# A change to a kernel

A Trainium2 kernel in raw Bass for eight cores. Each change is traced through the code before it is run; then its result is given, and at the end why.

## The inputs

From the reference program:

~~~python
kernel_name = 'mk_seq_postln_d1_jaxref_2048_bb01e1'
def setup_inputs(seed: int = 0):
    np.random.seed(seed)
    _w = jnp.asarray
    def _L0_attn_setup():
        import jax, jax.numpy as jnp
        import numpy as np
        D_MODEL = 2048
        N_HEADS = 16
        HEAD_DIM = D_MODEL // N_HEADS
        WINDOW = 256
        G = 16
        LN_EPS = 1e-05
        def _sparse_mask(T, dtype=jnp.float32):
            i = jnp.arange(T)[:, None]
            j = jnp.arange(T)[None, :]
            band = (j <= i) & (j >= i - WINDOW + 1)
            neg = jnp.array(-jnp.inf, dtype)
            mask = jnp.full((G + T, G + T), neg, dtype)
            mask = mask.at[:G, :].set(0.0)
            mask = mask.at[:, :G].set(0.0)
            mask = mask.at[G:, G:].set(jnp.where(band, jnp.array(0.0, dtype), neg))
            return mask
        key = jax.random.key(seed)
        ks = jax.random.split(key, 6)
        B, T, D = (2, 2048, D_MODEL)
        s = 1.0 / np.sqrt(D)
        return {'x': jax.random.normal(ks[0], (B, T, D), jnp.float32), 'global_tokens': jax.random.normal(ks[1], (1, G, D), jnp.float32) * 0.02, 'ln_scale': jnp.ones((D,), jnp.float32), 'ln_bias': jnp.zeros((D,), jnp.float32), 'Wq': jax.random.normal(ks[2], (D, D), jnp.float32) * s, 'Wk': jax.random.normal(ks[3], (D, D), jnp.float32) * s, 'Wv': jax.random.normal(ks[4], (D, D), jnp.float32) * s, 'Wo': jax.random.normal(ks[5], (D, D), jnp.float32) * s}
    _L0_attn_in = _L0_attn_setup()
    def _L0_ffn_setup():
        import jax, jax.numpy as jnp
        import numpy as np
        DIM = 2048
        HID = 5632
        ZERO_POINT = 128.0
        def _qlinear(x, wq, scale):
            W = (wq.astype(jnp.float32) - ZERO_POINT) * scale[:, None]
            return jnp.einsum('bsd,hd->bsh', x, W)
        key = jax.random.key(seed)
        ks = jax.random.split(key, 7)
        B, S = (4, 2048)
        sg = jax.random.uniform(ks[1], (HID,)) * (0.02 / np.sqrt(DIM)) + 0.0001
        su = jax.random.uniform(ks[3], (HID,)) * (0.02 / np.sqrt(DIM)) + 0.0001
        sd = jax.random.uniform(ks[5], (DIM,)) * (0.02 / np.sqrt(HID)) + 0.0001
        return {'x': jax.random.normal(ks[0], (B, S, DIM), dtype=jnp.float32), 'wq_gate': jax.random.randint(ks[2], (HID, DIM), 0, 256, dtype=jnp.int32), 's_gate': sg, 'wq_up': jax.random.randint(ks[4], (HID, DIM), 0, 256, dtype=jnp.int32), 's_up': su, 'wq_down': jax.random.randint(ks[6], (DIM, HID), 0, 256, dtype=jnp.int32), 's_down': sd}
    _L0_ffn_in = _L0_ffn_setup()
    _d = {
        "L0_attn_x": _L0_attn_in["x"],
        "L0_attn_global_tokens": _L0_attn_in["global_tokens"],
        "L0_attn_ln_scale": _L0_attn_in["ln_scale"],
        "L0_attn_ln_bias": _L0_attn_in["ln_bias"],
        "L0_attn_Wq": _L0_attn_in["Wq"],
        "L0_attn_Wk": _L0_attn_in["Wk"],
        "L0_attn_Wv": _L0_attn_in["Wv"],
        "L0_attn_Wo": _L0_attn_in["Wo"],
        "L0_ffn_wq_gate": _L0_ffn_in["wq_gate"],
        "L0_ffn_s_gate": _L0_ffn_in["s_gate"],
        "L0_ffn_wq_up": _L0_ffn_in["wq_up"],
        "L0_ffn_s_up": _L0_ffn_in["s_up"],
        "L0_ffn_wq_down": _L0_ffn_in["wq_down"],
        "L0_ffn_s_down": _L0_ffn_in["s_down"],
    }
    _x0 = _d["L0_attn_x"]
    _d["L0_attn_x"] = jax.random.normal(jax.random.fold_in(jax.random.key(seed), 1), (8, 2048, 2048), dtype=_x0.dtype)
    del _x0
    return _d
~~~

## The kernel

This version passes the check below. Parts that the changes do not touch are left out, as marked.

~~~python
import numpy as np
import ml_dtypes
import concourse.bass as bass
import concourse.mybir as mybir
from concourse.bass_utils import run_bass_kernel_spmd
F32 = mybir.dt.float32
BF16 = mybir.dt.bfloat16
I32 = mybir.dt.int32
I16 = mybir.dt.int16
AX = mybir.AxisListType
AF = mybir.ActivationFunctionType
ALU = mybir.AluOpType
bfdt = ml_dtypes.bfloat16
D = 2048
T = 2048
NH = 16
HD = 128
G = 16
HID = 5632
NHB = HID // 128
NCK = NHB // 4
WIN = 256
NT = T // 128
NB = T // 512
ND = D // 128
EPS = 1e-5
QSCALE = float(HD) ** -0.5
NEG = -1.0e30
KB = 1024
SW = 400
class Sem:
    def __init__(self, nc, name):
        self.g = nc.semaphore(name)
        self.h = self.g.__enter__()
        self.n = 0
    @property
    def tok(self):
        return (self, self.n)
class Queues:
    def __init__(self, done):
        self.done = done
        self.q = {w: [] for w in ("pe", "dve", "act", "sp", "pool")}
        self.seen = {}
    def _need(self, who, toks):
        need = []
        for tk in toks:
            if tk is not None and tk[1] > self.seen.get((who, tk[0]), 0):
                self.seen[(who, tk[0])] = tk[1]
                need.append(tk)
        return need
    def op(self, who, fn, *toks, inc=True):
        need = self._need(who, toks)
        sem = self.done[who] if inc else None
        if sem is not None:
            sem.n += 1
        self.q[who].append((need, fn, sem, 1))
        return (sem, sem.n) if sem is not None else None
    def dma(self, who, sem, out, in_, *toks):
        need = self._need(who, toks)
        sem.n += 16
        self.q[who].append((need, lambda e: e.dma_start(out=out, in_=in_), sem, 16))
        return (sem, sem.n)
    def wait(self, who, *toks):
        self.q[who].append((self._need(who, toks), None, None, 0))
    def emit(self, blk):
        for who, put in (("pe", blk.tensor), ("dve", blk.vector), ("act", blk.scalar),
                         ("sp", blk.sync), ("pool", blk.gpsimd)):
            def body(e, items=self.q[who]):
                for need, fn, sem, k in items:
                    for s, n in need:
                        e.wait_ge(s.h, n)
                    if fn is not None:
                        ins = fn(e)
                        if sem is not None:
                            ins.then_inc(sem.h, k)
            put(body)
def build_nc():
    nc = bass.Bass("TRN2", target_bir_lowering=False)
    x_in = nc.dram_tensor("x", [T, D], F32, kind="ExternalInput").ap()
    g_in = nc.dram_tensor("g", [128, ND * G], F32, kind="ExternalInput").ap()
    lnw_in = nc.dram_tensor("lnw", [128, ND], F32, kind="ExternalInput").ap()
    lnb_in = nc.dram_tensor("lnb", [128, ND], F32, kind="ExternalInput").ap()
    wq_in = nc.dram_tensor("wq", [NH, 128, D], F32, kind="ExternalInput").ap()
    wk_in = nc.dram_tensor("wk", [NH, 128, D], F32, kind="ExternalInput").ap()
    wv_in = nc.dram_tensor("wv", [NH // 2, 128, ND * 256], F32, kind="ExternalInput").ap()
    wo_in = nc.dram_tensor("wo", [4, 128, ND * 512], F32, kind="ExternalInput").ap()
    wg_in = nc.dram_tensor("wg", [NHB, 128, D], I32, kind="ExternalInput").ap()
    wu_in = nc.dram_tensor("wu", [NHB, 128, D], I32, kind="ExternalInput").ap()
    wd_in = nc.dram_tensor("wd", [4, NCK, 128, 2048], I32, kind="ExternalInput").ap()
    sg_in = nc.dram_tensor("sgv", [128, NHB], F32, kind="ExternalInput").ap()
    su_in = nc.dram_tensor("suv", [128, NHB], F32, kind="ExternalInput").ap()
    sd_in = nc.dram_tensor("sdv", [128, D], F32, kind="ExternalInput").ap()
    id_in = nc.dram_tensor("ident", [128, 128], BF16, kind="ExternalInput").ap()
    mk_in = nc.dram_tensor("mask", [128, 256], F32, kind="ExternalInput").ap()
    ms_in = nc.dram_tensor("msplit", [128, 256], BF16, kind="ExternalInput").ap()
    out_dram = nc.dram_tensor("out", [T, D], F32, kind="ExternalOutput").ap()
    r2_dram = nc.dram_tensor("r2sp", [T, D], F32, kind="Internal").ap()
    ao_dram = nc.dram_tensor("aosp", [NH, 128, T], BF16, kind="Internal").ap()
    v2_dram = nc.dram_tensor("v2sp", [4, 8, 128, 512], F32, kind="Internal").ap()
    def sems(name, n):
        return [Sem(nc, "%s%d" % (name, i)) for i in range(n)]
    s_c = sems("s_c", 5)
    s_g = Sem(nc, "s_g")
    s_sd = Sem(nc, "s_sd")
# ... lines 105 to 115 left out
    s_v2l = sems("s_v2l", 2)
    s_r2l = sems("s_r2l", 2)
    s_r2b = sems("s_r2b", 8)
    s_out = sems("s_out", 2)
    Q = Queues({"pe": Sem(nc, "s_pe"), "dve": Sem(nc, "s_dve"), "act": Sem(nc, "s_act"),
                "sp": None, "pool": Sem(nc, "s_pool")})
    op, dma = Q.op, Q.dma
    from contextlib import ExitStack
    outer = ExitStack()
    def sba(name, cols, dt):
        return outer.enter_context(nc.sbuf_tensor(name, [128, cols], dt))
    ident = sba("identt", 128, BF16)
    lnw = sba("lnwt", ND, F32)
    lnb = sba("lnbt", ND, F32)
    sgt = sba("sgtt", NHB, F32)
    sut = sba("sutt", NHB, F32)
    epsv = sba("epsvt", 1, F32)
    smt = sba("smt", 8 * 32, F32)
    pb = [outer.enter_context(nc.psum_tensor("pb%d" % i, [128, 512], F32)) for i in range(8)]
    base = (nc.sbuf_base + 63) // 64 * 64
    def at(name, cols, dt, off):
        return nc.alloc_sbuf_tensor_at(name, [128, cols], dt, offset=base + off)
    X2, HM, GU, WD, TP, SD = 0, 64 * KB, 152 * KB, 176 * KB, 192 * KB, 196 * KB
    xnfm = at("xnfmt", ND * T, BF16, X2)
    xt = [at("xt%d" % i, D, F32, o) for i, o in enumerate(
        (HM, HM + 8 * KB, HM + 16 * KB, HM + 24 * KB, GU + 8 * KB, HM + 56 * KB))]
    n1 = [at("n1t%d" % i, D, BF16, HM + 32 * KB + 4 * KB * i) for i in range(8)]
# ... lines 143 to 145 left out
    kb = [at("kbt%d" % i, T, BF16, GU + (20 - 16 * i) * KB) for i in range(2)]
    vb = [at("vbt%d" % i, NT * 256, BF16, (WD, GU + 8 * KB)[i]) for i in range(2)]
    A0 = HM + 80 * KB
    sm = [at("smx%d" % i, SW, F32, A0 + 1600 * i) for i in range(3)]
# ... lines 150 to 153 left out
    zg = at("zgt", 256, BF16, A1 + 2048)
    msplit = at("msplitt", 256, BF16, A1 + 2560)
    aostg = [at("aostg%d" % i, 512, BF16, A1 + 3072 + 1024 * i) for i in range(2)]
    vg = [[at("vgt%d" % (4 * i + k), 256, BF16, A1 + 8192 + 512 * (4 * i + k)) for k in range(4)]
          for i in range(2)]
    kg = [at("kgt%d" % i, G, BF16, A1 + 6144 + 64 * i) for i in range(2)]
    rsum = [at("rsumt%d" % i, 4, F32, A1 + 6272 + 32 * i) for i in range(3)]
    mask = at("maskt", 256, F32, A1 + 6400)
    g_fm = at("g_fmt", ND * G, BF16, A1 + 7424)
    xn2 = [at("xn2t%d" % p, ND * 1024, BF16, X2 + 32 * KB * p) for p in range(2)]
    hmid = at("hmidt", NHB * 1024, BF16, HM)
    woT = at("woTt", 4 * ND * 512, BF16, HM)
    aob = [at("aobt%d" % i, NH * 256, BF16, o) for i, o in enumerate(
        (HM + 64 * KB, HM + 72 * KB, X2 + 56 * KB, HM + 80 * KB))]
    gut = [(at("wgt%d" % i, D, BF16, GU + 8 * KB * i),
# ... lines 169 to 177 left out
    r2at = [at("r2at%d" % i, D, F32, X2 + 16 * KB + 8 * KB * i) for i in range(2)]
    v2bt = [at("v2bt%d" % i, D, F32, X2 + 8 * KB * i) for i in range(8)]
    def stat_slot(i):
        o = i * 32
        return dict(st=smt[:, o:o + 24], ag=smt[:, o + 24:o + 26], mean=smt[:, o + 24:o + 25],
                    var=smt[:, o + 25:o + 26], sq=smt[:, o + 26:o + 27],
                    rstd=smt[:, o + 27:o + 28], blk=lambda k: smt[:, o + 6 * k:o + 6 * k + 6])
    def rstd_of(sl, *toks):
        t1 = op("dve", lambda e: e.bn_aggr(sl["ag"], sl["st"]), *toks)
        t2 = op("act", lambda e: e.activation(sl["sq"], sl["var"], AF.Sqrt,
                                              bias=epsv[:, 0:1]), t1)
        return op("dve", lambda e: e.reciprocal(sl["rstd"], sl["sq"]), t2)
    def rstd_exp_ln(sl, *toks):
        t1 = op("dve", lambda e: e.bn_aggr(sl["ag"], sl["st"]), *toks)
        t2 = op("act", lambda e: e.activation(sl["sq"], sl["var"], AF.Ln, bias=epsv[:, 0:1]), t1,
                t_eps)
        return op("act", lambda e: e.activation(sl["rstd"], sl["sq"], AF.Exp, scale=-0.5), t2)
    t_id = dma("act", s_c[0], ident[:, :], id_in[:, :])
    dma("act", s_c[1], lnw[:, :], lnw_in[:, :])
    t_ln = dma("act", s_c[1], lnb[:, :], lnb_in[:, :])
    t_eps = op("dve", lambda e: e.memset(epsv[:, :], EPS))
    op("act", lambda e: e.activation(stat_slot(7)["sq"], epsv[:, 0:1], AF.Ln), t_eps)
    for b in pg + pt + vg[0] + vg[1] + [zg]:
        t_zero = op("dve", lambda e, b=b: e.memset(b[:, :], 0.0))
    t_x1 = {}
    t_n1 = {}
    t_n1free = {}
    t_wqk = {}
    t_wqkfree = {}
    t_wv = {}
    t_wvfree = {}
    def xslot(tt):
        return tt if tt < 6 else (tt - 6) % 4
    def load_x1(tt, *toks):
        t_x1[tt] = dma("sp", s_x[xslot(tt)], xt[xslot(tt)][:, :],
                       x_in[tt * 128:(tt + 1) * 128, :],
                       t_n1[tt - 6 if tt < 10 else tt - 4] if tt >= 6 else None, *toks)
    def wslot(h, q):
        return 2 * (h % 2) + q
    def load_wqk(h, *toks):
        for q, src in ((0, wk_in), (1, wq_in)):
            s = wslot(h, q)
            t_wqk[(h, q)] = dma("pool", s_wqk[s], wqk[s][:, :], src[h],
                                t_wqkfree.get((h - 2, q)), *toks)
    def load_wv(j, *toks):
        t_wv[j] = dma("pool", s_wv, wvt[:, :], wv_in[j], t_wvfree.get(j - 1), *toks)
    for tt in range(4):
        load_x1(tt)
    t_g = dma("pool", s_g, g_fm[:, :], g_in[:, :])
    t_mask = dma("sp", s_c[2], mask[:, :], mk_in[:, :])
    t_msplit = dma("sp", s_c[4], msplit[:, :], ms_in[:, :])
    load_wv(0, t_x1[2])
    load_wqk(0)
    load_x1(4, t_wv[0])
    load_x1(5)
    bfree = {}
    t_rstd1 = {}
    def ln1_stats(tt):
        sl = stat_slot(tt % 4)
        for e4 in range(4):
            t1 = op("dve", lambda e, e4=e4: e.bn_stats(
                sl["blk"](e4), xt[xslot(tt)][:, e4 * 512:(e4 + 1) * 512]), t_x1[tt])
        t_rstd1[tt] = rstd_exp_ln(sl, t1)
    def ln1_norm(tt):
        sl = stat_slot(tt % 4)
        t_n1[tt] = op("dve", lambda e: e.tensor_scalar(
            n1[tt % 8][:, :], xt[xslot(tt)][:, :], sl["mean"], sl["rstd"], ALU.subtract, ALU.mult),
            t_rstd1[tt], t_n1free.get(tt - 8))
        for nx in (tt + 6, tt + 4):
            if nx < NT and (nx < 10) == (nx == tt + 6):
                load_x1(nx)
    t_xn = {}
    trb = {k: pb[k][:, :].bitcast(BF16) for k in (2, 3, 4, 5, 6, 7)}
    def transposed(tiles, banks):
        n = len(tiles)
        per = 4 // n
        w = n * 128
        for g in range(ND // per):
            k, who = banks[g % len(banks)]
            def f(e, g=g, k=k):
                for m in range(per):
                    for i, tt in enumerate(tiles):
                        c = g * per + m
                        o = (m * n + i) * 128
                        ins = e.transpose(trb[k][:, o:o + 128],
                                          n1[tt % 8][:, c * 128:(c + 1) * 128], ident[:, :])
                return ins
            t1 = op("pe", f, t_id, *[t_n1[tt] for tt in tiles], bfree.get(k))
            for tt in tiles:
                t_n1free[tt] = t1
            for m in range(per):
                c = g * per + m
                dst = xnfm[:, c * T + tiles[0] * 128:c * T + tiles[0] * 128 + w]
                src = trb[k][:, m * w:(m + 1) * w]
                if who == "act":
                    t2 = op("act", lambda e, c=c, dst=dst, src=src: e.activation(
                        dst, src, AF.Identity, scale=lnw[:, c:c + 1], bias=lnb[:, c:c + 1]),
                        t1, t_ln)
                else:
                    t2 = op("dve", lambda e, c=c, dst=dst, src=src: e.tensor_scalar(
                        dst, src, lnw[:, c:c + 1], lnb[:, c:c + 1], ALU.mult, ALU.add), t1, t_ln)
            bfree[k] = t2
            for tt in tiles:
                t_xn.setdefault(tt, {})[who] = t2
            yield 4
    t_kq = {}
    t_kg = {}
    t_v = {}
    t_vg = {}
    t_s = {}
    t_pv = {}
    npj = [0]
    def pj_bank():
        npj[0] += 1
        return (0, 1)[npj[0] % 2]
    def proj_kq(h, q, b, pair=None):
        w = wqk[wslot(h, q)]
        bank = pj_bank()
        dst = (kb, qb)[q][h % 2]
        c0, n = (b * 512, 512) if pair is None else (b * 512 + pair * 256, 256)
        toks = [t for i in range(c0 // 128, (c0 + n) // 128) for t in t_xn[i].values()]
        for dc in range(ND):
            t1 = op("pe", lambda e, dc=dc: e.matmul(
                pb[bank][:, 0:n], w[:, dc * 128:(dc + 1) * 128],
                xnfm[:, dc * T + c0:dc * T + c0 + n],
                start=(dc == 0), stop=(dc == ND - 1)),
                t_wqk[(h, q)], *toks, bfree.get(bank), inc=(dc == ND - 1))
            if dc < ND - 1:
                yield n // 256
        t_wqkfree[(h, q)] = t1
        bfree[bank] = t_kq[(h, q, b)] = op("act", lambda e: e.activation(
            dst[:, c0:c0 + n], pb[bank][:, 0:n], AF.Copy,
            scale=QSCALE if q else 1.0), t1, t_s.get((h - 2, NT - 1)))
        yield n // 256
    def spare_bank():
        n = nstep[0] - 2
        return pj_bank() if n < 16 else 7 - 2 * (n // 4 % 2)
    def proj_kg(h):
        w = wqk[wslot(h, 0)]
        bank = spare_bank()
        def f(e):
            for dc in range(ND):
                ins = e.matmul(pb[bank][:, 0:G], w[:, dc * 128:(dc + 1) * 128],
                               g_fm[:, dc * G:(dc + 1) * G], start=(dc == 0), stop=(dc == ND - 1))
            return ins
        t1 = op("pe", f, t_wqk[(h, 0)], t_g, bfree.get(bank))
        bfree[bank] = t_kg[h] = op("act", lambda e: e.copy(kg[h % 2][:, :], pb[bank][:, 0:G]),
                                   t1, t_s.get((h - 2, NT - 1)))
        yield 2
    def proj_v(j, tt, who):
        bank = pj_bank()
        dst = vb[j % 2]
        for dc in range(ND):
            t1 = op("pe", lambda e, dc=dc: e.matmul(
                pb[bank][:, 0:256], xnfm[:, dc * T + tt * 128:dc * T + (tt + 1) * 128],
                wvt[:, dc * 256:(dc + 1) * 256], start=(dc == 0), stop=(dc == ND - 1)),
                t_wv[j], *t_xn[tt].values(), bfree.get(bank), inc=(dc == ND - 1))
            if dc < ND - 1:
                yield 1
        t_wvfree[j] = t1
        out = dst[:, tt * 256:(tt + 1) * 256]
        if who == "act":
            t2 = op("act", lambda e: e.copy(out, pb[bank][:, 0:256]), t1, t_n1[4] if j == 1 else None,
                    t_pv.get((2 * j - 3, NT - 1)))
        else:
            t2 = op("dve", lambda e: e.tensor_copy(out, pb[bank][:, 0:256]), t1,
                    t_n1[4] if j == 1 else None,
                    t_pv.get((2 * j - 3, NT - 1)))
        bfree[bank] = t_v[(j, tt)] = t2
        yield 1
    t_vgz = {}
    def proj_vg(j):
        bank = spare_bank()
        def f(e):
            for i in range(2):
                for dc in range(ND):
                    ins = e.matmul(pb[bank][:, i * G:(i + 1) * G],
                                   wvt[:, dc * 256 + i * 128:dc * 256 + (i + 1) * 128],
                                   g_fm[:, dc * G:(dc + 1) * G], start=(dc == 0), stop=(dc == ND - 1))
            return ins
        t1 = op("pe", f, t_wv[j], t_g, bfree.get(bank))
        t_wvfree[j] = t1
        z = zg[:, :].rearrange("p (i u k) -> p i u k", i=2, u=4)
        for u in range(4):
            t2 = op("act", lambda e, u=u: e.copy(
                z[:, :, u, 0:G], pb[bank][:, 0:2 * G].rearrange("p (i k) -> p i k", i=2)),
                t1, t_zero, t_vg.get(j - 1))
        bfree[bank] = t_vgz[j] = t2
        yield 4
    def turn_vg(j):
        n = nstep[0] - 2
        bank = 7 if n < 16 else 7 - 2 * (n // 4 % 2)
        dst = pb[bank][:, :].bitcast(BF16)
        def f(e):
            for i in range(2):
                ins = e.transpose(dst[:, i * 128:(i + 1) * 128], zg[:, i * 128:(i + 1) * 128],
                                  ident[:, :])
            return ins
        t1 = op("pe", f, t_vgz[j], bfree.get(bank))
        for u in range(4):
            t2 = op("act", lambda e, u=u: e.copy(
                vg[j % 2][u][32 * u:32 * u + G, :], dst[32 * u:32 * u + G, 0:256]),
                t1, t_zero, t_pv.get((2 * j - 3, NT - 1)))
        bfree[bank] = t_vg[j] = t2
        yield 1
    t_exp = {}
    t_p = {}
# ... lines 385 to 388 left out
    def lo_of(t):
        return 256 if t == 0 else 128
    def u_scores(u):
        h, t = units[u]
        lo, par, bank = lo_of(t), h % 2, 2 + u % 2
        s0 = max(2 - t, 0) * 128
        def f(e):
            e.matmul(pb[bank][:, s0:384], qb[par][:, t * 128:(t + 1) * 128],
                     kb[par][:, (t - 2) * 128 + s0:(t + 1) * 128], start=True, stop=True)
            return e.matmul(pb[bank][:, 384:SW], qb[par][:, t * 128:(t + 1) * 128], kg[par][:, :],
                            start=True, stop=True)
        t1 = op("pe", f, t_kq[(h, 0, t // 4)], t_kq[(h, 1, t // 4)], t_kg[h], bfree.get(bank))
# ... lines 401 to 403 left out
        if t >= 2:
            t2 = op("dve", lambda e: e.copy_predicated(
                own, mask[:, 0:128].bitcast(I32), pb[bank][:, 0:128]), t1, t_mask)
        else:
            t2 = op("dve", lambda e: e.tensor_tensor(own, own, mask[:, 128:256], ALU.add),
                    t1, t_mask)
        t3 = op("dve", lambda e: e.tensor_reduce(r[:, 0:1], pb[bank][:, lo:SW], AX.X, ALU.max,
                                                 negate=True), t2, t_exp.get(u - 3))
        bfree[bank] = t_exp[u] = op("act", lambda e: e.activation(
            s[:, lo:SW], pb[bank][:, lo:SW], AF.Exp, bias=r[:, 0:1], scale=1.0,
            accum_out=r[:, 1:2]), t3, t_p.get(u - 3))
    def u_norm(u):
        h, t = units[u]
        lo = lo_of(t)
        s, r = sm[u % 3], rsum[u % 3]
        t1 = op("dve", lambda e: e.reciprocal(r[:, 2:3], r[:, 1:2]), t_exp[u])
        op("dve", lambda e: e.tensor_scalar(
            pn[u % 3][:, lo - 128:256], s[:, lo:384], r[:, 2:3], None, ALU.mult),
            t1, t_t.get(u - 3))
        t_p[u] = op("dve", lambda e: e.tensor_scalar(
            pg[u // 4 % 2][:, 32 * (u % 4):32 * (u % 4) + G], s[:, 384:SW], r[:, 2:3], None,
            ALU.mult), t_zero, t_t.get(u // 4 * 4 - 5))
    def u_trans(u):
# ... lines 427 to 430 left out
        def f(e):
            ins = e.transpose(trb[k][:, 0:128], pn[u % 3][:, 128:256], ident[:, :])
            if t > 0:
                ins = e.transpose(trb[k][:, 128:256], pn[u % 3][:, 0:128], ident[:, :])
            if end == 384:
                ins = e.transpose(trb[k][:, 256:384], pg[u // 4 % 2][:, :], ident[:, :])
            return ins
        free = t_pv.get(units[u - 3]) if u >= 3 else None
        t_t[u] = op("pe", f, t_p[u], bfree.get(k))
        t1 = op("dve", lambda e: e.copy_predicated(
            p[:, 0:256].rearrange("p (a k) -> p a k", a=2),
            msplit[:, :].rearrange("p (a k) -> p a k", a=2).bitcast(I16),
            trb[k][:, 0:128].unsqueeze(1).broadcast_to([128, 2, 128])), t_t[u], free, t_msplit, t_zero)
        if t > 0:
            t1 = op("act", lambda e: e.copy(p[:, 256:end + 128], trb[k][:, 128:end]), t1, free)
        bfree[k] = t_pt[u] = t1
    def u_pv(u):
# ... lines 448 to 451 left out
        def f(e):
            ps = pb[k][:, (t % 4) * 128:(t % 4 + 1) * 128]
            for kt, c in ((t - 2, 0), (t - 1, 2), (t, 1)):
                if kt >= 0:
                    ins = e.matmul(ps, vb[j % 2][:, kt * 256 + o:kt * 256 + o + 128],
                                   p[:, c * 128:(c + 1) * 128],
                                   start=(t % 4 == 0 and kt == max(t - 2, 0)), stop=False)
            if t % 4 == 3:
                for i in range(4):
                    ins = e.matmul(pb[k][:, i * 128:(i + 1) * 128], vg[j % 2][i][:, o:o + 128],
                                   p[:, 384:512], start=False, stop=(i == 3))
            return ins
        t_pv[(h, t)] = op("pe", f, t_pt[u], t_v[(j, t)], t_vg[j], bfree.get(k))
        if t % 4 == 3:
            b = (h * 4 + t // 4)
            bfree[k] = op("dve", lambda e: e.tensor_copy(aostg[b % 2][:, :], pb[k][:, :]),
                          t_pv[(h, t)], t_ao.get(b - 2))
            t_ao[b] = dma("sp", s_ao[b % 2], ao_dram[h][:, (t // 4) * 512:(t // 4 + 1) * 512],
                          aostg[b % 2][:, :], bfree[k])
    def draw(stream, weight):
        while weight > 0:
            w = next(stream, None)
            if w is None:
                return
            weight -= w
    def step(unit, stream, weight):
        u = None
        if unit is not None:
            units.append(unit)
            u = len(units) - 1
            u_scores(u)
            nstep[0] = u
        else:
            nstep[0] += 1
        n = nstep[0]
        if 0 <= n - 1 < len(units):
            u_norm(n - 1)
        draw(stream, weight / 3)
        if 0 <= n - 2 < len(units):
            u_trans(n - 2)
        draw(stream, weight / 3)
        if 0 <= n - 3 < len(units):
            u_pv(n - 3)
        draw(stream, weight / 3)
    nstep = [0]
    def chain(*gens):
        for g in gens:
            for w in g:
                yield w
    def weave(main, side, every):
        have = 0
        for w in main:
            have += w
            yield w
            if have >= every:
                have -= every
                x = next(side, None)
                if x is not None:
                    yield x
        for x in side:
            yield x
    def kq(h, b):
        return chain(proj_kq(h, 0, b), proj_kq(h, 1, b))
    def vt(j, tiles, who):
        return chain(*[proj_v(j, tt, who) for tt in tiles])
    BIG = 1 << 30
    AA = ((6, "act"), (7, "act"))
    AD = ((6, "act"), (7, "dve"))
    def run(*gens):
        draw(chain(*gens), BIG)
    def ln1_next():
        tt = lnq[0]
        lnq[0] += 1
        if tt + 1 < NT:
            ln1_stats(tt + 1)
        ln1_norm(tt)
    def S(tt):
        if tt < NT:
            ln1_stats(tt)
        return
        yield
    def N(tt):
        if tt < NT:
            ln1_norm(tt)
        return
        yield
    def SN(*tiles):
        return chain(*[g for tt in tiles for g in (S(tt + 1), N(tt))])
    def tr(*tiles, banks=AA):
        return transposed(list(tiles), banks)
    def V(*tiles):
        return vt(0, tiles, "act")
    def P(h, q, b):
        return proj_kq(h, q, b)
    AAAD = ((6, "act"), (7, "act"), (6, "act"), (7, "dve"))
    run(S(0), N(0))
    for tt in range(4):
        st = tr(tt, banks=AAAD)
        draw(st, 8)
        if tt < 3:
            run(S(tt + 1), st, N(tt + 1))
        else:
            run(st)
    load_wqk(1, t_x1[7])
    run(V(0, 1, 2, 3), proj_vg(0), S(4), proj_kg(0), turn_vg(0), N(4), P(0, 0, 0), S(5), N(5))
    run(weave(P(0, 1, 0), tr(4, 5), 4), S(6), V(4, 5), N(6), S(7))
    st = chain(N(7), weave(chain(proj_kg(1), P(1, 0, 0)), tr(6, 7), 4))
    for t in range(4):
        step((0, t), iter(()), 6)
    run(st, S(8), V(6, 7), N(8), P(0, 0, 1), S(9), N(9), S(10))
    run(weave(chain(P(0, 1, 1), SN(10), P(1, 1, 0)), tr(8, 9), 8))
    run(weave(chain(SN(11), P(1, 0, 1), P(1, 1, 1)), tr(10, 11), 8))
    run(V(8, 9, 10, 11), SN(12), P(0, 0, 2), SN(13))
    run(weave(chain(P(0, 1, 2), SN(14), P(1, 0, 2)), tr(12, 13), 8))
    run(SN(15))
    st = weave(chain(P(1, 1, 2), V(12, 13)), tr(14, 15), 8)
    for t in range(4, 8):
        step((0, t), st, 20)
    run(st)
    st = chain(V(14, 15), kq(0, 3), kq(1, 3))
    draw(st, 20)
    for t in range(8, 12):
        step((0, t), st, 20)
    draw(st, 20)
    for t in range(12, 16):
        step((0, t), st, 20)
    draw(st, BIG)
    t_xt_done = t_n1[NT - 1]
    t_n1_done = t_n1free[NT - 1]
    t_wo = [None] * 4
    def load_wo(i):
        sl, ch = i // 4, i % 4
        c0 = ch * ND * 128
        t_wo[sl] = dma("pool", s_wos[sl],
                       woT[:, sl * ND * 512 + c0:sl * ND * 512 + c0 + ND * 128],
                       wo_in[sl][:, c0:c0 + ND * 128], t_xt_done, t_n1_done)
    load_wqk(2)
    load_wv(1)
    load_wqk(3)
    AOB = (0, 1, 2, 3, 0, 1, 3, 0)
    t_aob = {}
# ... lines 593 to 595 left out
    def load_aob(b):
        t_aob[b] = dma("sp", s_aob[AOB[b]],
                       aob[AOB[b]][:, :].rearrange("p (h k) -> p h k", h=NH),
                       ao_dram[:, :, b * 256:(b + 1) * 256].rearrange("h p k -> p h k"),
                       *[t_aofree[i] for i in range(b) if AOB[i] == AOB[b]], t_ao[4 * (NH - 1) + b // 2],
                       (t_proj_done if b else t_wqkfree[(NH - 2, 1)]),
                       *(t_attn if AOB[b] == 3 else ()))
    def load_x(tt):
        t_x[tt] = dma("sp", s_xr[tt % 2], v1t[tt % 2][:, :],
                      x_in[tt * 128:(tt + 1) * 128, :], t_r2.get(tt - 2),
                      t_wvfree[NH // 2 - 1], t_pv[(NH - 3, NT - 1)])
    order = iter([(h, t) for h in range(NH) for t in range(NT)][16:])
    for h in range(2, NH):
        j = h // 2
        for b in range(NB):
            v = []
            if h == 2:
                v = [vt(1, range(4 * b, 4 * b + 4), "dve")]
            elif h % 2 == 0:
                v = [vt(j, range(8 + 2 * b, 10 + 2 * b), "dve")]
            elif j + 1 < NH // 2:
                v = [vt(j + 1, range(2 * b, 2 * b + 2), "dve")]
            head = [proj_kg(h)] if b == 0 else []
            if b == 0:
                gens = head + [kq(h, b)] + v
            else:
                gens = head + v + [kq(h, b)]
            if h == 2 and b == 0:
                gens = gens[:-1] + [proj_vg(1)] + gens[-1:] + [turn_vg(1)]
            if h % 2 == 1 and j + 1 < NH // 2 and b == NB - 1:
                gens = [proj_vg(j + 1)] + gens[:-1] + [turn_vg(j + 1)] + gens[-1:]
            weight = 64 + (64 if h == 2 else 32 if v else 0)
            st = chain(*gens)
            i = (h - 2) * NB + b
            n = 5 if i % 4 == 1 and i < 48 else 4
            draw(st, 12)
            for _ in range(n):
                step(next(order), st, (weight - 12) / n)
            if h == NH - 1 and b == 2:
                load_aob(0)
                load_x(0)
                load_x(1)
            draw(st, BIG)
            if i % 3 == 2 and i // 3 < 16:
                load_wo(i // 3)
        if h % 2 == 0 and j + 1 < NH // 2:
            load_wv(j + 1)
        if h + 2 < NH:
            load_wqk(h + 2)
    t_proj_done = (Q.done["pe"], Q.done["pe"].n)
    t_sd = [None]
# ... lines 647 to 651 left out
    nsil = [0]
    def load_gu(p, hb, *toks):
        s = hb % 3
        dma("pool", s_gu[s], gut[s][0][:, :], wg_in[hb], t_attn[0], *toks)
        t_gul[(p, hb)] = dma("pool", s_gu[s], gut[s][1][:, :], wu_in[hb])
    def center(tile, *toks):
        return op("dve", lambda e: e.tensor_scalar(tile[:, :], tile[:, :], -128.0, None,
                                                   ALU.add), *toks)
    def center_gu(p, hb):
        center(gut[hb % 3][0], t_gul[(p, hb)])
        t_guw[(p, hb)] = center(gut[hb % 3][1])
# ... lines 663 to 668 left out
        bank = 6 + b % 2
        def f(e):
            for k in range(4):
                c = 4 * b + k
                ins = e.transpose(trv[bank - 6][:, k * 128:(k + 1) * 128],
                                  n2t[tt % 2][:, c * 128:(c + 1) * 128], ident[:, :])
            return ins
        t1 = op("pe", f, t_n2[tt], bfree.get(bank))
        t_n2free[tt] = t1
        dst = xn2[p][:, :].rearrange("p (c k) -> p c k", c=ND)
        bfree[bank] = t_xn2[tt] = op("act", lambda e: e.copy(
            dst[:, 4 * b:4 * b + 4, tl * 128:(tl + 1) * 128],
            trv[bank - 6][:, 0:512].rearrange("p (c k) -> p c k", c=4)), t1)
    def wo_tile(tt):
        b, half = tt // 2, tt % 2
        sl = stat_slot(tt % 2)
        v1 = v1t[tt % 2]
        for e4 in range(4):
# ... lines 687 to 719 left out
    st = wo_tile(0)
# ... lines 721 to 728 left out
    for tt in range(1, NT):
        draw(wo_tile(tt), BIG)
        if tt in (4, 7, 10):
# ... lines 732 to 745 left out
                def f(e, gu=gu, bank=bank, tc=tc):
                    for dc in range(ND):
                        ins = e.matmul(pb[bank][:, :], w[gu][:, dc * 128:(dc + 1) * 128],
                                       xn2[p][:, dc * 1024 + tc * 512:dc * 1024 + tc * 512 + 512],
                                       start=(dc == 0), stop=(dc == ND - 1))
                    return ins
# ... lines 752 to 770 left out
    def gate_up(p, hook):
        for hb in range(NHB):
            hook(hb)
            gate_up_block(p, hb)
# ... lines 775 to 777 left out
    def nwd(p):
        return 4 if p == 0 else 10
    def load_wd(p, k, *toks):
        b = k % nwd(p)
        t_wdl[(p, k)] = dma("pool", s_wd[b], wdt[b][:, :], wd_in[k // NCK, k % NCK], *toks)
    def center_wd(p, k):
        t_wdw[(p, k)] = center(wdt[k % nwd(p)], t_wdl[(p, k)])
    def down_mm(p, k, ti, first, last, *toks):
        def f(e):
            for j in range(4):
                hb = (k % NCK) * 4 + j
                ins = e.matmul(pb[ti][:, :],
                               hmid[:, hb * 1024 + ti * 128:hb * 1024 + (ti + 1) * 128],
                               wdt[k % nwd(p)][:, j * 512:(j + 1) * 512],
                               start=(first and j == 0), stop=(last and j == 3))
            return ins
        return op("pe", f, t_wdw[(p, k)], *toks)
    def after_chunk(p, k, t1, tail_hook):
        t_dn[(p, k)] = t1
        n = nwd(p)
        if k + n < 4 * NCK:
            load_wd(p, k + n, t1)
        tail_hook(k)
        if k + 2 < 4 * NCK:
            center_wd(p, k + 2)
# ... lines 803 to 821 left out
    def ln3_load(ti):
        s = ti % 2
        last = [t_v2s[(e, j)] for e in range(3, 4) for j in range(8)] if ti < 2 else []
        a = dma("sp", s_v2l[s], v2at[s][:, :].rearrange("p (e k) -> p e k", e=4),
                v2_dram[:, ti].rearrange("e p k -> p e k"),
                t_v2s[(0, ti)], t_v2s[(1, ti)], t_v2s[(2, ti)], t_v2s[(3, ti)],
                t_lnst.get(ti - 2), *last)
        b = dma("sp", s_r2l[s], r2at[s][:, :], r2_dram[ti * 128:(ti + 1) * 128, :],
                t_r2[ti], t_lnst.get(ti - 2))
        t_lnld[ti] = (a, b)
    def ln3_tile(ti):
        s = ti % 2
        sl = stat_slot(s)
        v = v2at[s]
        t1 = op("dve", lambda e: e.tensor_tensor(v[:, :], v[:, :], r2at[s][:, :], ALU.add),
                *t_lnld[ti])
        for e4 in range(4):
# ... lines 839 to 844 left out
    def down_b():
# ... lines 846 to 851 left out
        t_add = {}
        def evac(e4, ti, t1):
            s = ti % 2
            vs = v2bt[ti][:, e4 * 512:(e4 + 1) * 512]
            bfree[ti] = op("dve", lambda e: e.tensor_tensor(
                silt[s][:, :], pb[ti][:, :], sd_bc[:, e4 * 512:(e4 + 1) * 512], ALU.mult),
                t1, sil_free.get(s))
            who = "pool" if e4 < 3 else "dve"
            t_add[ti] = sil_free[s] = op(who, lambda e: e.tensor_tensor(vs, vs, silt[s][:, :], ALU.add),
                                         bfree[ti], t_res[ti])
        def stats(e4, ti):
            sl = stat_slot(ti)
            t_st[ti] = op("dve", lambda e: e.bn_stats(
                sl["blk"](e4), v2bt[ti][:, e4 * 512:(e4 + 1) * 512]), t_add[ti])
# ... lines 866 to 906 left out
    def hook_a(hb):
        if hb == 1:
            for b in range(4):
                transpose_quarter(NT - 1, b)
            t_sd[0] = dma("sp", s_sd, sd_bc[:, :], sd_in[:, :], t_n2free[NT - 1], t_n2free[NT - 2])
        if NHB - 8 <= hb < NHB - 4:
            load_wd(0, hb - NHB + 8, t_r2[NT - 1], t_r2[NT - 2])
        if hb == NHB - 1:
            center_wd(0, 0)
            center_wd(0, 1)
    gate_up(0, hook_a)
    def hook_d(k):
        if k in (4 * NCK - 16, 4 * NCK - 12, 4 * NCK - 8):
            load_gu(1, (k - 4 * NCK + 16) // 4, t_gu[(0, NHB - 1)])
        if k == 4 * NCK - 3:
            center_gu(1, 0)
            center_gu(1, 1)
# ... lines 924 to 926 left out
    def hook_b(hb):
        if hb >= 3 and hb % 5 == 3 and hb // 5 < 8:
            ti = hb // 5
            ln3_tile(ti)
            if ti + 2 < 8:
                ln3_load(ti + 2)
        if NHB - 8 <= hb < NHB - 4:
            load_wd(1, hb - NHB + 8, t_dn[(0, 4 * NCK - 1)])
        if hb == NHB - 1:
            center_wd(1, 0)
            center_wd(1, 1)
# ... lines 938 to 940 left out
    down_b()
    Q.wait("sp", *[s.tok for s in s_out])
    with nc.Block() as blk:
        Q.emit(blk)
    outer.close()
    return nc
def host_prepare(L0_attn_x, L0_attn_global_tokens, L0_attn_ln_scale, L0_attn_ln_bias,
                 L0_attn_Wq, L0_attn_Wk, L0_attn_Wv, L0_attn_Wo,
                 L0_ffn_wq_gate, L0_ffn_s_gate, L0_ffn_wq_up, L0_ffn_s_up,
                 L0_ffn_wq_down, L0_ffn_s_down):
    ac = np.ascontiguousarray
    x = np.asarray(L0_attn_x, dtype=np.float32)
    g = ac(np.asarray(L0_attn_global_tokens, np.float32).reshape(G, ND, 128)
           .transpose(2, 1, 0).reshape(128, ND * G))
    lnw = ac(np.asarray(L0_attn_ln_scale, np.float32).reshape(ND, 128).T)
    lnb = ac(np.asarray(L0_attn_ln_bias, np.float32).reshape(ND, 128).T)
    def warr(w, nslice, csz):
        return ac(np.asarray(w, np.float32).T.reshape(ND, 128, nslice, csz)
                  .transpose(2, 1, 0, 3).reshape(nslice, 128, ND * csz))
    def warr_i(w, nslice, csz):
        return ac(np.asarray(w, np.int32).T.reshape(ND, 128, nslice, csz)
                  .transpose(2, 1, 0, 3).reshape(nslice, 128, ND * csz).astype(np.int32))
    wq = warr(L0_attn_Wq, NH, HD)
    wk = warr(L0_attn_Wk, NH, HD)
    wv = warr(L0_attn_Wv, NH // 2, 256)
    wo = warr(L0_attn_Wo, 4, 512)
    wg = warr_i(L0_ffn_wq_gate, NHB, 128)
    wu = warr_i(L0_ffn_wq_up, NHB, 128)
    wd = ac(np.asarray(L0_ffn_wq_down, np.int32).T.reshape(NCK, 4, 128, 4, 512)
            .transpose(3, 0, 2, 1, 4).reshape(4, NCK, 128, 2048))
    sg = ac(np.asarray(L0_ffn_s_gate, np.float32).reshape(NHB, 128).T)
    su = ac(np.asarray(L0_ffn_s_up, np.float32).reshape(NHB, 128).T)
    sd = ac(np.broadcast_to(np.asarray(L0_ffn_s_down, np.float32).reshape(1, D), (128, D)))
    ident = np.eye(128, dtype=bfdt)
    row = np.arange(128)[:, None]
    col = np.arange(128)[None, :]
    mask = np.concatenate([np.where(col > row, 1.0, 0.0), np.where(col <= row, 0.0, NEG)],
                          axis=1).astype(np.float32)
    msplit = np.concatenate([np.where(col < row, 1.0, 0.0), np.where(col >= row, 1.0, 0.0)],
                            axis=1).astype(bfdt)
    shared = dict(g=g, lnw=lnw, lnb=lnb, wq=wq, wk=wk, wv=wv, wo=wo,
                  wg=wg, wu=wu, wd=wd, sgv=sg, suv=su, sdv=sd,
                  ident=ident, mask=mask, msplit=msplit)
    in_maps = []
    for core in range(8):
        m = dict(shared)
        m["x"] = ac(x[core])
        in_maps.append(m)
    return in_maps
_NC_CACHE = {}
def kernel(**inputs):
    in_maps = host_prepare(**inputs)
    if "nc" not in _NC_CACHE:
        _NC_CACHE["nc"] = build_nc()
    nc = _NC_CACHE["nc"]
    res = run_bass_kernel_spmd(nc, in_maps, core_ids=list(range(8)))
    out = np.stack([np.asarray(res.results[i]["out"]) for i in range(8)], axis=0)
    return out.astype(np.float32)
~~~

## The check

Each version is built for the chip and then run in the instruction-level simulator with its race detector on. The run must end, and the outputs must be finite and agree with the reference within bounds. A version can fail by a data race, a semaphore race, a deadlock, NaN or inf, wrong values, a read of memory that it has not written, or a refusal by the build. The simulator fills memory that was never written with NaN and refuses most reads of bytes that still belong to an earlier tile. The race detector takes semaphore waits and drains, with what follows from them, as order. Queue order serves between TensorE's matmuls and transposes, except in the row-tile case below; on another engine it does not order a compute instruction's write after an earlier compute instruction's read, whatever the distance. It also counts as data races, when nothing orders them, two engines on one PSUM bank and 32-partition quadrant, reads included; two matmuls from different row tiles of one tiling mode into one bank and quadrant; and two Pool instructions in which different Q7 cores both read or both write the same 16 partitions, the cores being counted from each operand's start partition. A wait on an engine's compute instruction covers its earlier compute instructions. Most reads of SBUF or PSUM bytes last written under another tensor's name are refused, padding included.

## Change 1, to the kernel above

~~~diff
--- before.py
+++ after.py
@@ -78,8 +78,7 @@
     nc = bass.Bass("TRN2", target_bir_lowering=False)
     x_in = nc.dram_tensor("x", [T, D], F32, kind="ExternalInput").ap()
     g_in = nc.dram_tensor("g", [128, ND * G], F32, kind="ExternalInput").ap()
-    lnw_in = nc.dram_tensor("lnw", [128, ND], F32, kind="ExternalInput").ap()
-    lnb_in = nc.dram_tensor("lnb", [128, ND], F32, kind="ExternalInput").ap()
+    lnp_in = nc.dram_tensor("lnp", [128, 2 * ND], F32, kind="ExternalInput").ap()
     wq_in = nc.dram_tensor("wq", [NH, 128, D], F32, kind="ExternalInput").ap()
     wk_in = nc.dram_tensor("wk", [NH, 128, D], F32, kind="ExternalInput").ap()
     wv_in = nc.dram_tensor("wv", [NH // 2, 128, ND * 256], F32, kind="ExternalInput").ap()
@@ -125,8 +124,8 @@
     def sba(name, cols, dt):
         return outer.enter_context(nc.sbuf_tensor(name, [128, cols], dt))
     ident = sba("identt", 128, BF16)
-    lnw = sba("lnwt", ND, F32)
-    lnb = sba("lnbt", ND, F32)
+    lnp = sba("lnpt", 2 * ND, F32)
+    lnw, lnb = lnp[:, 0:ND], lnp[:, ND:2 * ND]
     sgt = sba("sgtt", NHB, F32)
     sut = sba("sutt", NHB, F32)
     epsv = sba("epsvt", 1, F32)
@@ -187,14 +186,8 @@
         t2 = op("act", lambda e: e.activation(sl["sq"], sl["var"], AF.Sqrt,
                                               bias=epsv[:, 0:1]), t1)
         return op("dve", lambda e: e.reciprocal(sl["rstd"], sl["sq"]), t2)
-    def rstd_exp_ln(sl, *toks):
-        t1 = op("dve", lambda e: e.bn_aggr(sl["ag"], sl["st"]), *toks)
-        t2 = op("act", lambda e: e.activation(sl["sq"], sl["var"], AF.Ln, bias=epsv[:, 0:1]), t1,
-                t_eps)
-        return op("act", lambda e: e.activation(sl["rstd"], sl["sq"], AF.Exp, scale=-0.5), t2)
     t_id = dma("act", s_c[0], ident[:, :], id_in[:, :])
-    dma("act", s_c[1], lnw[:, :], lnw_in[:, :])
-    t_ln = dma("act", s_c[1], lnb[:, :], lnb_in[:, :])
+    t_ln = dma("act", s_c[1], lnp[:, :], lnp_in[:, :])
     t_eps = op("dve", lambda e: e.memset(epsv[:, :], EPS))
     op("act", lambda e: e.activation(stat_slot(7)["sq"], epsv[:, 0:1], AF.Ln), t_eps)
     for b in pg + pt + vg[0] + vg[1] + [zg]:
@@ -223,21 +216,29 @@
         t_wv[j] = dma("pool", s_wv, wvt[:, :], wv_in[j], t_wvfree.get(j - 1), *toks)
     for tt in range(4):
         load_x1(tt)
+    load_wv(0, t_x1[2])
     t_g = dma("pool", s_g, g_fm[:, :], g_in[:, :])
-    t_mask = dma("sp", s_c[2], mask[:, :], mk_in[:, :])
-    t_msplit = dma("sp", s_c[4], msplit[:, :], ms_in[:, :])
-    load_wv(0, t_x1[2])
     load_wqk(0)
     load_x1(4, t_wv[0])
     load_x1(5)
+    t_mask = dma("sp", s_c[2], mask[:, :], mk_in[:, :])
+    t_msplit = dma("sp", s_c[4], msplit[:, :], ms_in[:, :])
     bfree = {}
+    t_ag1 = {}
     t_rstd1 = {}
     def ln1_stats(tt):
         sl = stat_slot(tt % 4)
         for e4 in range(4):
-            t1 = op("dve", lambda e, e4=e4: e.bn_stats(
+            op("dve", lambda e, e4=e4: e.bn_stats(
                 sl["blk"](e4), xt[xslot(tt)][:, e4 * 512:(e4 + 1) * 512]), t_x1[tt])
-        t_rstd1[tt] = rstd_exp_ln(sl, t1)
+            if e4 == 3:
+                t_ag1[tt] = op("dve", lambda e: e.bn_aggr(sl["ag"], sl["st"]))
+            yield 0
+    def ln1_rstd(tt):
+        sl = stat_slot(tt % 4)
+        op("act", lambda e: e.activation(sl["sq"], sl["var"], AF.Ln, bias=epsv[:, 0:1]),
+           t_ag1[tt], t_eps)
+        t_rstd1[tt] = op("act", lambda e: e.activation(sl["rstd"], sl["sq"], AF.Exp, scale=-0.5))
     def ln1_norm(tt):
         sl = stat_slot(tt % 4)
         t_n1[tt] = op("dve", lambda e: e.tensor_scalar(
@@ -248,7 +249,7 @@
                 load_x1(nx)
     t_xn = {}
     trb = {k: pb[k][:, :].bitcast(BF16) for k in (2, 3, 4, 5, 6, 7)}
-    def transposed(tiles, banks):
+    def transposed(tiles, banks, mid=None):
         n = len(tiles)
         per = 4 // n
         w = n * 128
@@ -276,9 +277,11 @@
                 else:
                     t2 = op("dve", lambda e, c=c, dst=dst, src=src: e.tensor_scalar(
                         dst, src, lnw[:, c:c + 1], lnb[:, c:c + 1], ALU.mult, ALU.add), t1, t_ln)
+                for tt in tiles:
+                    t_xn.setdefault(tt, {})[c] = t2
+                if mid is not None and c == mid[0]:
+                    mid[1]()
             bfree[k] = t2
-            for tt in tiles:
-                t_xn.setdefault(tt, {})[who] = t2
             yield 4
     t_kq = {}
     t_kg = {}
@@ -295,13 +298,13 @@
         bank = pj_bank()
         dst = (kb, qb)[q][h % 2]
         c0, n = (b * 512, 512) if pair is None else (b * 512 + pair * 256, 256)
-        toks = [t for i in range(c0 // 128, (c0 + n) // 128) for t in t_xn[i].values()]
+        tiles = range(c0 // 128, (c0 + n) // 128)
         for dc in range(ND):
             t1 = op("pe", lambda e, dc=dc: e.matmul(
                 pb[bank][:, 0:n], w[:, dc * 128:(dc + 1) * 128],
                 xnfm[:, dc * T + c0:dc * T + c0 + n],
                 start=(dc == 0), stop=(dc == ND - 1)),
-                t_wqk[(h, q)], *toks, bfree.get(bank), inc=(dc == ND - 1))
+                t_wqk[(h, q)], *[t_xn[i][dc] for i in tiles], bfree.get(bank), inc=(dc == ND - 1))
             if dc < ND - 1:
                 yield n // 256
         t_wqkfree[(h, q)] = t1
@@ -331,7 +334,7 @@
             t1 = op("pe", lambda e, dc=dc: e.matmul(
                 pb[bank][:, 0:256], xnfm[:, dc * T + tt * 128:dc * T + (tt + 1) * 128],
                 wvt[:, dc * 256:(dc + 1) * 256], start=(dc == 0), stop=(dc == ND - 1)),
-                t_wv[j], *t_xn[tt].values(), bfree.get(bank), inc=(dc == ND - 1))
+                t_wv[j], t_xn[tt][dc], bfree.get(bank), inc=(dc == ND - 1))
             if dc < ND - 1:
                 yield 1
         t_wvfree[j] = t1
@@ -498,7 +501,7 @@
         for g in gens:
             for w in g:
                 yield w
-    def weave(main, side, every):
+    def pace(main, side, every):
         have = 0
         for w in main:
             have += w
@@ -508,8 +511,8 @@
                 x = next(side, None)
                 if x is not None:
                     yield x
-        for x in side:
-            yield x
+    def weave(main, side, every):
+        return chain(pace(main, side, every), side)
     def kq(h, b):
         return chain(proj_kq(h, 0, b), proj_kq(h, 1, b))
     def vt(j, tiles, who):
@@ -526,55 +529,59 @@
             ln1_stats(tt + 1)
         ln1_norm(tt)
     def S(tt):
-        if tt < NT:
-            ln1_stats(tt)
+        return ln1_stats(tt) if tt < NT else iter(())
+    def A(tt):
+        ln1_rstd(tt)
         return
         yield
     def N(tt):
-        if tt < NT:
-            ln1_norm(tt)
+        ln1_norm(tt)
         return
         yield
-    def SN(*tiles):
-        return chain(*[g for tt in tiles for g in (S(tt + 1), N(tt))])
+    def ANS(tt):
+        return chain(A(tt), N(tt), S(tt + 1))
+    def rolling(first):
+        for tt in range(first, NT):
+            for k, w in enumerate(S(tt)):
+                if k < 2:
+                    run((A, N)[k](tt - 1))
+                yield w
+        run(A(NT - 1), N(NT - 1))
+    SIX = list(zip((2, 3, 4, 5, 6, 7, 2, 3), ("act", "act", "dve", "act", "act", "dve", "act", "act")))
     def tr(*tiles, banks=AA):
         return transposed(list(tiles), banks)
-    def V(*tiles):
-        return vt(0, tiles, "act")
+    def V(*tiles, by="act"):
+        return vt(0, tiles, by)
     def P(h, q, b):
         return proj_kq(h, q, b)
-    AAAD = ((6, "act"), (7, "act"), (6, "act"), (7, "dve"))
-    run(S(0), N(0))
-    for tt in range(4):
-        st = tr(tt, banks=AAAD)
-        draw(st, 8)
-        if tt < 3:
-            run(S(tt + 1), st, N(tt + 1))
-        else:
-            run(st)
-    load_wqk(1, t_x1[7])
-    run(V(0, 1, 2, 3), proj_vg(0), S(4), proj_kg(0), turn_vg(0), N(4), P(0, 0, 0), S(5), N(5))
-    run(weave(P(0, 1, 0), tr(4, 5), 4), S(6), V(4, 5), N(6), S(7))
-    st = chain(N(7), weave(chain(proj_kg(1), P(1, 0, 0)), tr(6, 7), 4))
+    def tr0(tt):
+        b = [2 + (4 * tt + i) % 6 for i in range(4)]
+        return transposed([tt], list(zip(b, ("act", "act", "dve", "act"))),
+                          (5, lambda: ln1_rstd(tt + 1)) if tt < 3 else None)
+    run(S(0), A(0), N(0), S(1))
+    run(tr0(0), N(1), S(2))
+    run(tr0(1), N(2), S(3))
+    run(tr0(2), N(3), V(0, 1))
+    run(tr0(3), V(2, by="dve"), proj_vg(0), S(4), V(3), ANS(4))
+    load_wqk(1, t_x1[6])
+    run(P(0, 0, 0), proj_kg(0), turn_vg(0), A(5), N(5), P(0, 1, 0))
+    run(weave(tr(4, 5, banks=SIX), S(6), 8))
+    run(A(6), N(6), pace(V(4, 5), S(7), 6), A(7), N(7))
+    ln = chain(S(8), rolling(9))
+    run(pace(chain(proj_kg(1), P(1, 0, 0)), ln, 6))
+    run(weave(pace(P(1, 1, 0), ln, 8), tr(6, 7, banks=SIX), 4))
+    run(pace(P(0, 0, 1), ln, 8))
+    run(weave(pace(chain(P(0, 1, 1), V(6, 7), P(1, 0, 1), P(1, 1, 1)), ln, 8),
+              chain(tr(8, 9, banks=SIX), tr(10, 11, banks=SIX)), 8))
+    st = weave(pace(chain(V(8, 9), P(0, 0, 2), P(0, 1, 2), V(10, 11), P(1, 0, 2), P(1, 1, 2)), ln, 8),
+               chain(tr(12, 13), tr(14, 15)), 12)
     for t in range(4):
-        step((0, t), iter(()), 6)
-    run(st, S(8), V(6, 7), N(8), P(0, 0, 1), S(9), N(9), S(10))
-    run(weave(chain(P(0, 1, 1), SN(10), P(1, 1, 0)), tr(8, 9), 8))
-    run(weave(chain(SN(11), P(1, 0, 1), P(1, 1, 1)), tr(10, 11), 8))
-    run(V(8, 9, 10, 11), SN(12), P(0, 0, 2), SN(13))
-    run(weave(chain(P(0, 1, 2), SN(14), P(1, 0, 2)), tr(12, 13), 8))
-    run(SN(15))
-    st = weave(chain(P(1, 1, 2), V(12, 13)), tr(14, 15), 8)
-    for t in range(4, 8):
-        step((0, t), st, 20)
-    run(st)
-    st = chain(V(14, 15), kq(0, 3), kq(1, 3))
-    draw(st, 20)
-    for t in range(8, 12):
-        step((0, t), st, 20)
-    draw(st, 20)
-    for t in range(12, 16):
-        step((0, t), st, 20)
+        step((0, t), st, 50)
+    run(st, ln)
+    st = chain(V(12, 13), P(0, 0, 3), V(14, 15), P(0, 1, 3), kq(1, 3))
+    draw(st, 12)
+    for t in range(4, 16):
+        step((0, t), st, 15)
     draw(st, BIG)
     t_xt_done = t_n1[NT - 1]
     t_n1_done = t_n1free[NT - 1]
@@ -978,7 +985,7 @@
                           axis=1).astype(np.float32)
     msplit = np.concatenate([np.where(col < row, 1.0, 0.0), np.where(col >= row, 1.0, 0.0)],
                             axis=1).astype(bfdt)
-    shared = dict(g=g, lnw=lnw, lnb=lnb, wq=wq, wk=wk, wv=wv, wo=wo,
+    shared = dict(g=g, lnp=ac(np.concatenate([lnw, lnb], axis=1)), wq=wq, wk=wk, wv=wv, wo=wo,
                   wg=wg, wu=wu, wd=wd, sgv=sg, suv=su, sdv=sd,
                   ident=ident, mask=mask, msplit=msplit)
     in_maps = []
~~~

### Trace

1. The hunks in order.
- Inputs: `lnw_in`/`lnb_in` become one `lnp_in` [128, 32], one SBUF tensor `lnp` with two views, and one DMA on `s_c[1]`.
- `rstd_exp_ln` goes. Its chain is split between `ln1_stats` (DVE) and `ln1_rstd` (ACT).
- `load_wv(0)` and the mask loads change places.
- `ln1_stats` becomes a generator, with `t_ag1` as its token.
- `transposed` gains `mid` and records a token per column `c` in `t_xn`.
- `proj_kq` and `proj_v` wait on `t_xn[i][dc]`.
- `weave` is split into `pace` and `chain`.
- The head schedule is rewritten: banks 2 to 7 for transposes, `rolling`, new steps. The host concatenates `lnw` and `lnb`.

2. Packed parameters. The host gives two [128, 16] arrays, joined on axis 1 to [128, 32]. The DMA fills all of `lnp`, and `t_ln` is that DMA's token at 16 instead of 32. `lnw[:, c:c+1]` slices columns 0..15 and `lnb` slices columns 16..31 of the same named tensor. Every reader waits on `t_ln`. Values and name agree.

3. Load order. The Pool queue now waits on `t_x1[2]` before `load_wv(0)`, then loads `g_fm` and the head 0 weights. `t_x1[2]` comes from SP, whose first four loads wait on nothing. `load_x1(4, t_wv[0])` waits on Pool, and Pool does not wait on tile 4. The mask loads now sit behind tiles 4 and 5, but their readers come much later and hold tokens. No cycle arises here.

4. Do the generators find their keys? `run(S(0), A(0), N(0), S(1))` sets `t_ag1[0]`, then `t_rstd1[0]`, then `t_n1[0]`. `N(0)` issues `load_x1(6)`, since nx=6 is below 10, with `t_n1[0]`; nx=4 is not issued because (4<10) differs from (4==6). In `tr0(0)`, c==5 calls `ln1_rstd(1)`, and `t_ag1[1]` exists from `S(1)`. Tiles 2 and 3 follow the same way. `tr0(3)` has no `mid`, and `ANS(4)` supplies `A(4)` after `S(4)`. `load_wqk(1, t_x1[6])` finds its key.

5. Does the rolling stream keep ahead of the transposes? `ln` gives 4 items for `S(8)`, then 4 per tile. Item 6 runs N(8), item 10 N(9), item 14 N(10) and item 18 N(11). The pace over `proj_kg(1)` and `P(1, 0, 0)` has weight 34 at 6 per item, so 5 items. `P(1, 1, 0)` adds 4, and `P(0, 0, 1)` adds 4, which makes 13. `tr(8, 9)` needs items up to 10, so it is served. `tr(10, 11)` starts at the ninth side draw, when the stream is past item 20. The block weighs 128, so it gives 16 more items, 29 in all. Item 30 runs N(14) and exhaustion runs N(15), both before the eight draws of `tr(12, 13)` at 12 apiece are over. All keys exist when used.

6. Per-column tokens. For one tile, `per` is 4 and every c of 0..15 is written. For pairs, `per` is 2 over 8 groups, again all 16. The matmul with column dc reads `xnfm[:, dc * T + ...]`, exactly what the token of c=dc covers. The last matmul has dc=15, and earlier columns were waited on by earlier matmuls in the same PE queue. The old dictionary by `who` is no longer read in printed lines.

7. Banks. With `tr0`, tile 0 takes 2,3,4,5, tile 1 takes 6,7,2,3, tile 2 takes 4,5,6,7. Each transpose waits on `bfree.get(k)`, the last evacuation of that bank by its one engine. `u_scores` on banks 2 and 3 also waits on `bfree`. The first `step` comes after `tr(10, 11)`, and `SIX` no longer runs then. The chain per bank holds.

8. The waits that left with `rstd_exp_ln`. Before, `bn_aggr` took `*toks`, which held `t1`, the last `bn_stats`. Now the line is `t_ag1[tt] = op("dve", lambda e: e.bn_aggr(sl["ag"], sl["st"]))` with no token. `op` builds `need` only from tokens, so `emit` puts no `wait_ge` in front of it. Does anything between them supply one? For tt=0, slot 0, e4=3: `bn_stats` writes `smt[:, 18:24]`. The very next DVE instruction is this `bn_aggr`, reading `smt[:, 0:24]`. The four `bn_stats` wait only on `t_x1[0]`, a DMA semaphore, and only the first of them actually emits it. Nothing makes DVE wait on `s_dve` at the value of the last `bn_stats`.

9. Could the DVE pipeline flush stand for the order? The Trainium skill's VectorE page says the DRAIN after each op is not a data-visibility fence: a same-engine read-after-write with no semaphore between consecutive ops was measured stale. It was a small statistic or the tail of the previous output there, and the last block's six values are just such a tail. Nor does the check grant DVE queue order for this pair: it counts waits and drains. So the read of `sl["st"]` is unordered against the write by its neighbour. This holds on every schedule and on all 16 tiles, since `bn_aggr` always follows e4==3 at once, before the `yield`.

10. The ACT side. `ln1_rstd` issues Ln into `sl["sq"]` after `t_ag1[tt]`. Then comes Exp reading `sl["sq"]`, written as `op("act", ... AF.Exp, scale=-0.5))` with no token. The old line passed `t2`. The two are adjacent on ACT, with no wait on `s_act`. The same page notes a stale read for a ScalarE accumulator output used by the next op, and the check gives ScalarE no queue order either. This is a second unordered pair of the same kind.

11. Reuse of stat slots. `S(tt+4)` writes slot tt%4, whose `st` was read by `bn_aggr(tt)`. `N(tt)` waits on `t_rstd1[tt]`, an ACT increment that follows a wait on `t_ag1[tt]`, and DVE passes it before `S(tt+4)`. That write after read is covered transitively.

12. Left-out lines. `wqk`, `wvt` and `qb` placement is in omitted lines, so the effect of `t_x1[6]` in place of `t_x1[7]` on those bytes cannot be judged here.

13. Ranking. The certain fault is the DVE pair of step 8, met at tile 0 ahead of everything else in the kernel, and the ACT pair of step 10 is next. Wrong values would be a consequence, but the race detector is expected to stop on the `smt` access first. Scheduling, keys and banks look sound. The forecast is a data race between `bn_stats` and `bn_aggr`.

Verdict before the run: it fails with a data race (chance of passing: 5 in 100).

### Result

The version failed with a data race.

~~~text
RaceCondition: Single-core race (core 0)
READ(smt) without proper synchronization with prior op WRITE(smt) which is DVE instruction #16, but this READ is only synchronized with DVE instructions through #0.
Prior Instruction I-18224 : DVE BNStats out=[dt.float32@smt_set:[[256, 128], [1, 6]]] in=[dt.float32@xt0_44_set:[[2048, 128], [1, 512]]]  update:S[s_dve]++1
Current Instruction I-18228 : DVE BNStatsAggregate out=[dt.float32@smt_set+24:[[256, 128], [1, 2]]] in=[dt.float32@smt_set:[[256, 128], [1, 24]]]  update:S[s_dve]++1
~~~

## Trying a fix

Step 8 found this fault: the message's READ, I-18228, is the tokenless `bn_aggr` over 24 columns of `smt`, ordered only through DVE #0. The WRITE I-18224 is DVE #16, a `bn_stats` of tile 0. Step 10's ACT pair, Ln then tokenless Exp, needs its token too.

~~~diff
--- before.py
+++ after.py
@@ -230,14 +230,14 @@
         sl = stat_slot(tt % 4)
         for e4 in range(4):
-            op("dve", lambda e, e4=e4: e.bn_stats(
+            t1 = op("dve", lambda e, e4=e4: e.bn_stats(
                 sl["blk"](e4), xt[xslot(tt)][:, e4 * 512:(e4 + 1) * 512]), t_x1[tt])
             if e4 == 3:
-                t_ag1[tt] = op("dve", lambda e: e.bn_aggr(sl["ag"], sl["st"]))
+                t_ag1[tt] = op("dve", lambda e: e.bn_aggr(sl["ag"], sl["st"]), t1)
             yield 0
     def ln1_rstd(tt):
         sl = stat_slot(tt % 4)
-        op("act", lambda e: e.activation(sl["sq"], sl["var"], AF.Ln, bias=epsv[:, 0:1]),
-           t_ag1[tt], t_eps)
-        t_rstd1[tt] = op("act", lambda e: e.activation(sl["rstd"], sl["sq"], AF.Exp, scale=-0.5))
+        t2 = op("act", lambda e: e.activation(sl["sq"], sl["var"], AF.Ln, bias=epsv[:, 0:1]),
+                t_ag1[tt], t_eps)
+        t_rstd1[tt] = op("act", lambda e: e.activation(sl["rstd"], sl["sq"], AF.Exp, scale=-0.5), t2)
     def ln1_norm(tt):
         sl = stat_slot(tt % 4)
~~~

The wait on the fourth `bn_stats` covers all four writes before `bn_aggr`, and the wait on Ln covers `sq` before Exp. Both waits name the engine's own earlier increment, so neither can deadlock. They also order `bn_aggr(tt + 4)` after the read of `mean` by `ln1_norm(tt)`. Counts and space are unchanged. The remaining risk is a hidden fault in the new head schedule or in left-out placements that `t_x1[6]` exposes; passing is likely. Chance of passing: 86 in 100.

The patched version passed the check.

The run confirms that the patched version has no race left that the detector sees; it was not run on a chip. The patch cures the fault by ordering each read after its producer, and gives up no part of the change. The `t2` hunk was not tested alone, so its need is not proven by a run. `ln1_next` still calls `ln1_stats(tt + 1)` as a plain function, which now issues nothing; no printed line calls `ln1_next`.

## Why change 1 failed

The rule is the check's: waits and drains order, and VectorE queue order does not serve for a read of what the same engine wrote. Before the change, `rstd_exp_ln` received the last `bn_stats` token as `*toks` and passed its own `t1` and `t2` on to Ln and Exp.

A chip is at risk too. The Trainium skill's VectorE page measured stale data in a same-engine read just after a write with no semaphore. Its measurements cover adjacent instructions, so the exposed pair is likely the fourth `bn_stats` and the aggregate. One intervening VectorE op removed the effect there, so the first block's values are less exposed.

The trace in hindsight. The forecast was right, and step 8 decided it. Step 8 singled out the last `bn_stats`; the message names the first of the same four, unordered for the same reason. Step 10's second pair is not in the message, since the run stopped before it could be reported; the patched version gives Exp its token as well. Step 12 rested on left-out lines. The patched version leaves the keys, banks, slot numbering and the `t_x1[6]` token as the change made them, so its pass settles those doubts for the simulator. Step 11 spoke of `st` only: the write of `mean` by `bn_aggr` for tile tt + 4, after its read by `ln1_norm` for tile tt, was already ordered in change 1, because `ln1_norm` for tile tt + 1 waits through ScalarE on a `bn_aggr` queued after that read; the restored `t1` wait orders it directly as well.

To carry over. When a helper that chained dependent operations is split into parts, check that a wait still orders each consumer after its producer, even when both sit side by side on VectorE or ScalarE.
